# Vision transformer layer: token selection, biased attention, top-two mixture of experts

A Trainium2 kernel in raw Bass, and a series of changes to it. Each change is traced through the code, then its result is given.

The kernel runs 16 images through one layer as a software pipeline: in step i the engines project and score image i, finish the attention of image i - 1, and do the output projection, second normalisation and gate logits of image i - 2. Every four images form a gate group, for which the vector engine picks two experts per token and counts places, and GpSimd scatters routing records into `meta_dram`. After the images, 39 tiles of 128 records are gathered, passed through their expert's two matrices, and scattered to `y_dram`, from which the rows are read back and added. Each engine has its own queue; semaphores with explicit counts order reads and writes, including those between dependent vector instructions, which `gate_step` counts at 28 per group.

## The inputs

The reference program's inputs, by name, type and shape:

~~~text
x: float32 [16, 4, 128, 256]
L0_tok_w1: float32 [32, 128]
L0_tok_b1: float32 [32]
L0_tok_w2: float32 [512, 32]
L0_tok_b2: float32 [512]
L0_attn_Wq: float32 [256, 256]
L0_attn_Wk: float32 [256, 256]
L0_attn_Wv: float32 [256, 256]
L0_attn_Wo: float32 [256, 256]
L0_attn_rel_emb: float32 [32, 16]
L0_ffn_Wg: float32 [256, 8]
L0_ffn_bg: float32 [8]
L0_ffn_W1: float32 [8, 256, 1024]
L0_ffn_b1: float32 [8, 1024]
L0_ffn_W2: float32 [8, 1024, 256]
L0_ffn_b2: float32 [8, 256]
~~~

## The kernel

This version passes the check below. Parts that the changes do not touch are left out, as marked.

~~~python
from contextlib import ExitStack
import numpy as np
import concourse.bass as bass
from concourse import mybir
F32 = mybir.dt.float32
I32 = mybir.dt.int32
ALU = mybir.AluOpType
ACT = mybir.ActivationFunctionType
AX = mybir.AxisListType
P = 128
B, G, S, D = 16, 4, 128, 256
DC = D // P
HEADS, HD = 16, 16
HPC = P // HD
CH = 4
NCH = HEADS // CH
TOKH = 32
E, H, TOPK = 8, 1024, 2
HC = H // P
BUCKETS, MAX_DIST = 32, 128
LN_EPS = 1e-5
GATE_EPS = 1e-12
NG = 4
N_TOK = B * S
SLOTS = N_TOK * TOPK
TILES = SLOTS // P + E - 1
REGION = N_TOK + P
LROWS = (E * REGION + P) // P
FOLD = 16
META = 4
HIGHEST = 3.0e38
def relative_buckets():
    r = np.arange(-(S - 1), S)
    half, exact = BUCKETS // 2, BUCKETS // 4
    far = np.maximum(np.abs(r), 1).astype(np.float32) / np.float32(exact)
    far = np.log(far) / np.float32(np.log(MAX_DIST / exact)) * np.float32(half - exact)
    far = np.minimum(exact + far.astype(np.int32), half - 1)
    bucket = np.where(r > 0, half, 0) + np.where(np.abs(r) < exact, np.abs(r), far)
    return (np.arange(BUCKETS)[:, None] == bucket[None, :]).astype(np.float32)
def vit_layer_kernel(nc, x, tok_w1, tok_b1, tok_w2, tok_b2, Wq, Wk, Wv, Wo, rel_emb,
                     Wg, bg, W1, b1, W2, b2, out):
    rel_hot = nc.inline_tensor(relative_buckets(), "rel_hot").ap()
    NREL = 2 * S - 1
    rel_dram = nc.dram_tensor("rel_dram", [HEADS, NREL + 1], F32)
    xn_dram = nc.dram_tensor("xn_dram", [N_TOK, D], F32)
    meta_dram = nc.dram_tensor("meta_dram", [E * REGION + P, META], F32)
    y_dram = nc.dram_tensor("y_dram", [SLOTS + P, D], F32)
    with ExitStack() as ctx:
        def sb(name, shape, dt=F32):
            return ctx.enter_context(nc.sbuf_tensor(name, shape, dt))
        def ps(name):
            return ctx.enter_context(nc.psum_tensor(name, [P, 512], F32))
        def sem(name):
            return ctx.enter_context(nc.semaphore(name))
# ... lines 55 to 146 left out
        LGC, RKC = DC * S, DC * S + E
# ... lines 148 to 192 left out
        GATE_N = 28
        PICKS_AT = 25
        def hcol(b, n=1):
            return h_all[:, bass.ds(b * D, n * D)]
        def chunks(t, n, w):
            return t.rearrange("p (n w) -> p n w", n=n, w=w)
        def over(t, n):
            return t.unsqueeze(2).to_broadcast([t.shape[0], t.shape[1], n])
        def under(t, n):
            return t.unsqueeze(1).to_broadcast([t.shape[0], n, t.shape[1]])
        def later(b, n=0):
            return not isinstance(b, int) or b > n
        def mask_keys(eng, b, c):
            eng.wait_ge(qk_sb, b + 1)
            if later(b):
                eng.wait_ge(s_ps, NCH * b)
            eng.tensor_tensor(
                chunks(kbd[:, c * HPC * S:(c + 1) * HPC * S], HPC, S),
                under(qkT[:, (DC + c) * S:(DC + c + 1) * S], HPC), over(hmask[:, :], S), ALU.mult) \
                .then_inc(k_sb[c], 1)
        def own_wait(eng):
            eng.sem_inc(waited[eng.engine], 1)
        def part(t, a, b):
            return t.rearrange("p (g b) -> p g b", g=G)[:, :, a:b]
        block = ctx.enter_context(nc.Block())
        @block.sync
        def _(sp):
# ... lines 220 to 235 left out
            def store_xn2(b):
                sp.wait_ge(ln2, LN2_N * (b + 1))
                sp.dma_start(xn_dram.ap()[bass.ds(b * S, S), :], xn2[:, :]).then_inc(xn2_out, 16)
            with sp.Fori(0, E) as e:
# ... lines 240 to 242 left out
                for u in range(2):
                    store_xn2(2 * e + u)
            sp.wait_ge(s_min, NCH * B)
            sp.dma_start(relb[:, 0:E * D], b2.rearrange("e d -> (e d)").partition_broadcast(P)) \
                .then_inc(b2_in, 16)
            sp.wait_ge(tables_ok, 1)
            sp.wait_ge(scat, 16 * TOPK * B)
            def load_records(j):
                row = sp.value_load(tile_row[0:1, bass.ds(j, 1)], min_val=0, max_val=E * REGION)
                sp.dma_start(metas[:, bass.ds(j * META, META)],
                             meta_dram.ap()[bass.ds(row, P), :]).then_inc(metas_in, 16)
            load_records(0)
            with sp.Fori(1, TILES) as j:
                sp.wait_ge(metas_in, 16 * j)
                load_records(j)
            sp.wait_ge(y_scat, 16 * TILES)
            sp.wait_ge(hid_ps, TILES)
            y_pairs = y_dram.ap()[0:SLOTS, :].rearrange("(b p k) d -> p b (k d)", p=P, k=TOPK)
# ... lines 261 to 272 left out
        def _(pool):
# ... lines 274 to 303 left out
            def rstd_of(i, ln, n, done):
                pool.wait_ge(ln, n)
                pool.wait_ge(dv_const, 1)
                pool.tensor_tensor(rstd[i][:, :], ve[i][:, :], minus_half[:, :], ALU.pow) \
                    .then_inc(done, 1)
            def scatter_records(g, a, b):
                pool.wait_ge(pos_ok, g + 2)
                pool.wait_ge(pad_out, 16)
                own_wait(pool)
                for i in range(a, b):
                    pool.indirect_dma_start(
                        out=meta_dram.ap()[:, :],
                        out_offset=bass.IndirectOffsetOnAxis(ap=pos[:, i:i + 1], axis=0),
                        in_=meta[:, i * META:(i + 1) * META], in_offset=None).then_inc(scat, 16)
            def records_out(g):
                pool.wait_ge(scat, 16 * NG * TOPK * (g + 1))
                pool.sem_inc(recs_out, 1)
            def step(i, front=True, late=True, nxt=True, batch=None, half=0):
                if nxt:
                    rstd_of(0, ln1, LN1_N * (i + 1) + 3, ln1_pow)
                if front:
                    mask_keys(pool, i, 1)
                if late:
                    rstd_of(1, ln2, LN2_N * (i - 2) + 3, ln2_pow)
                if batch is not None:
                    scatter_records(batch, half * NG, (half + 1) * NG)
                    if half == TOPK - 1:
                        records_out(batch)
            def group(g, last=False):
                step(g * NG + 6)
                step(g * NG + 7, nxt=not last)
                step(g * NG + 8, front=not last, nxt=not last, batch=g, half=0)
                step(g * NG + 9, front=not last, nxt=not last, batch=g, half=1)
            fold_steps = [0]
            def fold_images(n):
# ... lines 339 to 343 left out
                while w >= FOLD:
                    dst = part_sums[:, :, 0:w] if w > FOLD else chunks(folded, B, FOLD)[:, n * NG:(n + 1) * NG]
                    i = pool.tensor_tensor(dst, src[:, :, 0:w], src[:, :, w:2 * w], ALU.add)
                    if w > FOLD:
                        i.then_inc(xpart, 1)
# ... lines 349 to 362 left out
            group(B // NG - 2, last=True)
            pool.wait_ge(s_ps, NCH * B)
            pool.iota(tile_no, pattern=[[1, TILES]], base=0, channel_multiplier=0,
                      allow_small_or_imprecise_dtypes=True).then_inc(gp_late, 1)
            pool.memset(incl, 1.0).then_inc(gp_late, 1)
            pool.wait_ge(gp_late, 2)
            pool.affine_select(out=incl, in_=incl, compare_op=ALU.is_ge, fill=0.0, base=0,
                               pattern=[[1, E], [-1, E]], channel_multiplier=0).then_inc(gp_late, 1)
            scatter_records(B // NG - 1, 0, NG * TOPK)
            def gather(j):
                pool.wait_ge(tok_now_ok, j + 1)
                own_wait(pool)
                pool.indirect_dma_start(
                    out=xs, out_offset=None, in_=xn_dram.ap()[:, :],
                    in_offset=bass.IndirectOffsetOnAxis(ap=tok_now[:, 0:1], axis=0)) \
                    .then_inc(x_gath, 16)
            def scatter(j):
                pool.wait_ge(y_sb, j + 2)
                own_wait(pool)
                pool.indirect_dma_start(
                    out=y_dram.ap()[:, :],
                    out_offset=bass.IndirectOffsetOnAxis(ap=dst_now[:, 0:1], axis=0),
                    in_=yout, in_offset=None).then_inc(y_scat, 16)
            pool.wait_ge(xn2_out, 16 * B)
            gather(0)
            pool.wait_ge(xsT_ps, 1)
            gather(1)
            pool.wait_ge(xsT_ps, 2)
            gather(2)
            with pool.Fori(1, TILES - 2) as j:
                pool.wait_ge(xsT_ps, j + 2)
                gather(j + 2)
                scatter(j - 1)
            scatter(TILES - 3)
            scatter(TILES - 2)
            scatter(TILES - 1)
        @block.scalar
        def _(act):
            act.dma_start(rel_hot_s, rel_hot).then_inc(relemb_in, 16)
            act.dma_start(rel_emb_s, rel_emb).then_inc(relemb_in, 16)
            act.dma_start(tok_w1_raw, tok_w1).then_inc(small_in, 16)
            act.dma_start(chunks(tok_w2_raw, G, TOKH), tok_w2.rearrange("(c g) h -> c g h", g=G)) \
                .then_inc(small_in, 16)
            act.dma_start(tb1[:, :], tok_b1.unsqueeze(1)).then_inc(small_in, 16)
# ... lines 407 to 419 left out
            def select_hidden(n, a, b):
                act.wait_ge(tokh_ps, n + 1)
                act.activation(tokh[:, a:b], psG[0:TOKH, 256 + a:256 + b], ACT.Gelu_apprx_tanh,
                               bias=tb1[:, 0:1], scale=1.0 / D).then_inc(tokh_sb, 1)
            def select_exps(n, a, b):
                act.wait_ge(tl_step, 6 * n + 3)
                act.activation(part(te, a, b), part(tl, a, b), ACT.Exp).then_inc(te_sb, 1)
            def first_group(b):
                act.wait_ge(tl_step, 6 if isinstance(b, int) and b < NG else 12)
                act.activation(hcol(b), xw2[:, bass.ds(b * (G * D), D)], ACT.Copy,
                               scale=tsel[:, bass.ds(b, 1)]).then_inc(tok_first, 1)
            def cxT_evac(b):
                act.wait_ge(cxT_ps, b + 1)
                if later(b):
                    act.wait_ge(v_ps, min(b, B) if isinstance(b, int) else b)
                if isinstance(b, int) and b > B:
                    act.wait_ge(o_ps, b - 2)
                lo = 0 if later(b, 1) else DC * S
                hi = DC * S if isinstance(b, int) and b >= B else 2 * DC * S
                act.copy(cxT[:, lo:hi], psCX[:, lo:hi]).then_inc(cxT_sb, 1)
            def qk_evac(b):
                act.wait_ge(qk_ps, b + 1)
                if later(b):
                    act.wait_ge(s_ps, NCH * b)
                act.copy(qkT[:, :], psQK[:, :]).then_inc(qk_sb, 1)
            def pT_evac(b, c):
                act.wait_ge(pT_ps, NCH * b + c + 1)
                if isinstance(b, int) and b == 0 and c < 2:
                    pass
                else:
                    act.wait_ge(pv_ps, NCH * b + c - 1)
                act.copy(pT[c % 2][:, :], psP[c % 2][:, :]).then_inc(pT_sb, 1)
            def exp(b, u, c):
                act.wait_ge(s_min, NCH * b + c + 1)
                if c == 0 and later(b, 1):
                    act.wait_ge(s_rcp, b - 1)
# ... lines 456 to 463 left out
            def v_evac(b):
                act.wait_ge(v_ps, b + 1)
                if later(b):
                    act.wait_ge(pv_ps, NCH * b)
                if later(b, 1):
                    act.wait_ge(h2_sb, b - 1)
                act.copy(v_s[:, :], psVO[:, 0:D]).then_inc(v_sb, 1)
            def x2T_evac(b):
                act.wait_ge(x2T_ps, b + 1)
                if not (isinstance(b, int) and b == 0):
                    act.wait_ge(lg_ps, b)
                act.copy(x2T[:, :], psG[:, 0:DC * S]).then_inc(x2T_sb, 1)
            def step(i, u, front=True, back=True, late=True, nxt=True, batch=None):
                if nxt:
                    first_group(i + 1)
                if back:
                    exp(i - 1, 1 - u, 2)
                if front:
                    qk_evac(i)
                if back:
                    pT_evac(i - 1, 0)
                    pT_evac(i - 1, 1)
                    exp(i - 1, 1 - u, 3)
                if batch is not None:
                    gate_exps(batch)
                if back:
                    pT_evac(i - 1, 2)
                    pT_evac(i - 1, 3)
                if front:
                    exp(i, u, 0)
                if late:
                    x2T_evac(i - 2)
                if front:
                    exp(i, u, 1)
                if back or nxt:
                    cxT_evac(i + 1)
                if front:
                    v_evac(i)
            def gate_exps(g):
                act.wait_ge(gate_exp_in, g + 1)
                act.activation(gt["e"][:, :], gt["d"][:, :], ACT.Exp).then_inc(gate_exp, 1)
            select_hidden(0, 0, NG)
            select_exps(0, 0, NG)
            first_group(0)
            cxT_evac(0)
            step(0, 0, back=False, late=False)
            step(1, 1, late=False)
            select_hidden(1, NG, B)
            step(2, 0)
            select_exps(1, NG, B)
            for i in range(3, NG + 2):
                step(i, i % 2)
            def group(g, last=False):
                step(g * NG + 6, 0, batch=g)
                step(g * NG + 7, 1, nxt=not last)
                step(g * NG + 8, 0, front=not last, nxt=not last)
                step(g * NG + 9, 1, front=not last, back=not last, nxt=not last)
            with act.Fori(0, B // NG - 2) as g:
                group(g)
            group(B // NG - 2, last=True)
            gate_exps(B // NG - 1)
            act.wait_ge(tables_ok, 1)
            def hidden_activation(j):
                e = act.value_load(tile_e[0:1, bass.ds(j, 1)], min_val=0, max_val=E - 1)
                act.wait_ge(y_ps, j + 1)
                for c in range(HC):
                    if c % 4 == 0:
                        act.wait_ge(hT_ps, 2 * j + c // 4 + 1)
                    i = act.activation(hT[:, c * P:(c + 1) * P], psP[c // 4][:, c % 4 * P:(c % 4 + 1) * P],
                                       ACT.Gelu, bias=b1T[:, bass.ds(e * HC + c, 1)])
                    if c % 4 == 3:
                        i.then_inc(hT_sb, 1)
            hidden_activation(0)
            with act.Fori(1, TILES) as j:
                hidden_activation(j)
        @block.tensor
        def _(pe):
            pe.sem_inc(y_ps, 1)
            pe.wait_ge(relemb_in, 16 * 2)
            pe.matmul(psG[0:HEADS, 0:NREL], rel_emb_s, rel_hot_s, start=True, stop=True).then_inc(rel_ps, 1)
            pe.wait_ge(gp_const, 8)
            pe.wait_ge(small_in, 16 * 11)
            pe.wait_ge(dv_const, 2)
# ... lines 547 to 560 left out
            pe.wait_ge(setup_sb, 6)
            for c in range(NCH):
                pe.matmul((psS + psP)[c][:, :], mirror, rel_mirror[:, c * 512:(c + 1) * 512],
                          start=True, stop=True).then_inc(rel_ps, 1)
            def select_hiddens(n, a, b):
                pe.wait_ge(xsum_ok, n + 1)
                pe.wait_ge(rel_sb, 1)
                pe.matmul(psG[0:TOKH, 256 + a:256 + b], w1T_tok[:, :], xsum[:, a:b], start=True, stop=True) \
                    .then_inc(tokh_ps, 1)
            def select_logits(n, a, b):
                pe.wait_ge(tokh_sb, n + 1)
                for g in range(G):
                    i = pe.matmul(psG[:, 288 + g * B + a:288 + g * B + b], w2T_tok[:, g * P:(g + 1) * P],
                                  tokh[:, a:b], start=True, stop=True)
                i.then_inc(tl_ps, 1)
            def turn_both(b):
                if later(b, 1):
                    pe.wait_ge(ctx_ok, b - 1)
                    for c in range(DC):
# ... lines 580 to 599 left out
            def project_v(b):
                if later(b):
                    pe.wait_ge(v_sb, b)
                if later(b, 2):
                    pe.wait_ge(h2_sb, b - 2)
                for ic in range(DC):
                    i = pe.matmul(psVO[:, 0:D], x1T[:, ic * S:(ic + 1) * S], wT[2][:, ic * D:(ic + 1) * D],
                                  start=(ic == 0), stop=(ic == DC - 1))
                i.then_inc(v_ps, 1)
            def scores(b, c):
# ... lines 610 to 613 left out
                else:
                    pe.wait_ge(s_min, NCH * b + c - 1)
                w = c // (NCH // DC)
                pe.matmul(psS[c % 2][:, :], qkT[:, w * S:(w + 1) * S], kbd[:, c * CH * S:(c + 1) * CH * S],
                          start=True, stop=True).then_inc(s_ps, 1)
            def context(b, u, c):
                pe.wait_ge(s_exp, NCH * b + c + 1)
                if c >= 2 or later(b):
                    pe.wait_ge(pT_sb, NCH * b + c - 1)
                pr = prob[u % 2]
                for n in range(CH):
                    h = c * CH + n
                    i = pe.transpose(psP[c % 2][:, n * S:(n + 1) * S], pr[:, h * S:(h + 1) * S], ident[:, :])
                i.then_inc(pT_ps, 1)
            def values(b, c):
                if c == 0:
                    pe.wait_ge(v_sb, b + 1)
                    pe.wait_ge(cxT_sb, min(b + 2, B + 1) if isinstance(b, int) else b + 2)
                pe.wait_ge(pT_sb, NCH * b + c + 1)
                for n in range(CH):
                    h = c * CH + n
                    i = pe.matmul(psCX[:, h * HD:(h + 1) * HD], pT[c % 2][:, n * S:(n + 1) * S],
                                  v_s[:, h * HD:(h + 1) * HD], start=True, stop=True)
                i.then_inc(pv_ps, 1)
            def out_project(b):
                pe.wait_ge(cxT_sb, b + 3)
# ... lines 640 to 659 left out
            def gate_logits(b):
                pe.wait_ge(x2T_sb, b + 1)
                for c in range(DC):
                    i = pe.matmul(psG[:, LGC:LGC + E], x2T[:, c * S:(c + 1) * S], wg_s[:, c * E:(c + 1) * E],
                                  start=(c == 0), stop=(c == DC - 1))
                i.then_inc(lg_ps, 1)
            def ranks(g, last):
                pe.wait_ge(gate_step, GATE_N * g + PICKS_AT)
                pe.wait_ge(lg_sb, last)
                pe.matmul(psG[:, RKC:RKC + NG * E], before[:, :], gt["m"][:, :], start=True, stop=False)
                pe.matmul(psG[:, RKC:RKC + NG * E], ones[:, :], gt["pre"][:, :], start=False, stop=True) \
                    .then_inc(rank_ps, 1)
            def step(i, u, front=True, back=True, late=True, nxt=True, batch=None):
                if front:
                    project_qk(i)
                if back:
                    context(i - 1, 1 - u, 0)
                    context(i - 1, 1 - u, 1)
                if late:
                    out_project(i - 2)
                if front:
                    project_v(i)
                if batch is not None:
                    ranks(batch, batch * NG + 6)
                if back:
                    values(i - 1, 0)
                    context(i - 1, 1 - u, 2)
                    values(i - 1, 1)
                if front:
                    scores(i, 0)
                if back:
                    context(i - 1, 1 - u, 3)
                    values(i - 1, 2)
                if front:
                    scores(i, 1)
                if back:
                    values(i - 1, 3)
                if late:
                    turn_xn2(i - 2, batch)
                if front:
                    scores(i, 2)
                if back or nxt:
                    turn_both(i + 1)
                if front:
                    scores(i, 3)
                if late:
                    gate_logits(i - 2)
# ... lines 707 to 718 left out
            def group(g, last=False):
                step(g * NG + 6, 0)
                step(g * NG + 7, 1, nxt=not last)
                step(g * NG + 8, 0, front=not last, nxt=not last, batch=g)
                step(g * NG + 9, 1, front=not last, back=not last, nxt=not last)
# ... lines 724 to 729 left out
            def turn_xs(j):
                pe.wait_ge(x_gath, 16 * (j + 1))
                pe.wait_ge(xsT_sb, j)
                for c in range(DC):
                    i = pe.transpose(psQK[:, c * P:(c + 1) * P], xs[:, c * P:(c + 1) * P], ident[:, :])
                i.then_inc(xsT_ps, 1)
# ... lines 736 to 744 left out
            def turn_hidden(j):
                pe.wait_ge(hid_sb, j + 1)
                pe.wait_ge(hT_sb, 2 * j)
                for c in range(HC):
                    i = pe.transpose(psP[c // 4][:, c % 4 * P:(c % 4 + 1) * P], hpre[:, c * P:(c + 1) * P],
                                     ident[:, :])
                    if c % 4 == 3:
                        i.then_inc(hT_ps, 1)
            def second(j, e):
                pe.wait_ge(hT_sb, 2 * j + 2)
                pe.wait_ge(y_step, j + 1)
                for c in range(HC):
                    i = pe.matmul(psVO[:, 0:D], hT[:, c * P:(c + 1) * P],
                                  xw2[:, bass.ds(e * (HC * D) + c * D, D)],
                                  start=(c == 0), stop=(c == HC - 1))
                i.then_inc(y_ps, 1)
            def expert(j):
                return pe.value_load(tile_e[0:1, bass.ds(j, 1)], min_val=0, max_val=E - 1)
# ... lines 763 to 779 left out
        def _(dve):
            for s in (pos_ok, y_step, y_sb):
                dve.sem_inc(s, 1)
            dve.memset(minus_half[:, :], -0.5).then_inc(dv_const, 1)
            dve.memset(ones[:, :], 1.0)
            dve.memset(seen[:, :], 0.0).then_inc(dv_const, 1)
            dve.wait_ge(gp_const, 14)
            dve.tensor_scalar(pad_slot, pad_slot, P - 1, None, ALU.bitwise_and).then_inc(pad_ok, 1)
            dve.wait_ge(pad_ok, 1)
            dve.tensor_scalar(chunks(padrecs, LROWS, META)[:, :, 2:3], pad_slot.unsqueeze(2), float(SLOTS),
                              None, ALU.add).then_inc(pad_ok, 1)
            for t in range(4):
                dve.wait_ge(setup_ps, t + 1)
# ... lines 793 to 805 left out
            def select_weights(n, a, b):
# ... lines 807 to 809 left out
                dve.wait_ge(tl_ps, n + 1)
                dve.tensor_tensor(tl_v, part(psG[:, 288:288 + G * B], a, b), over(tb2[:, :], b - a), ALU.add) \
                    .then_inc(tl_step, 1)
                dve.wait_ge(tl_step, k + 1)
# ... lines 814 to 816 left out
                dve.wait_ge(te_sb, n + 1)
                dve.tensor_reduce(tsm[:, a:b], by_image(te_v), AX.X, ALU.add).then_inc(tl_step, 1)
                dve.wait_ge(tl_step, k + 4)
                dve.reciprocal(trc[:, a:b], tsm[:, a:b]).then_inc(tl_step, 1)
# ... lines 821 to 823 left out
            def norm_stats(i, src, sm, n):
                own_wait(dve)
                dve.bn_stats(st[i][:, :], src).then_inc(sm, 1)
                dve.wait_ge(sm, n + 1)
                own_wait(dve)
                dve.bn_aggr(mv[i][:, :], st[i][:, :]).then_inc(sm, 1)
                dve.wait_ge(sm, n + 2)
                dve.tensor_scalar(ve[i][:, :], mv[i][:, 1:2], LN_EPS, None, ALU.add).then_inc(sm, 1)
            def norm_out(i, src, sm, powd, b, dst):
                dve.wait_ge(powd, b + 1)
                dve.tensor_scalar(dst, src, mv[i][:, 0:1], rstd[i][:, 0:1], ALU.subtract, ALU.mult) \
                    .then_inc(sm, 1)
            def select_groups(b):
                dve.wait_ge(tok_first, b + 1)
                for g in range(1, G):
                    if g > 1:
                        dve.wait_ge(tok_acc, (G - 1) * b + g - 1)
                    dve.scalar_tensor_tensor(out=hcol(b), in0=xw2[:, bass.ds(b * (G * D) + g * D, D)],
                                             scalar=tsel[:, bass.ds(b + g * B, 1)], in1=hcol(b),
                                             op0=ALU.mult, op1=ALU.add).then_inc(tok_acc, 1)
                dve.wait_ge(tok_acc, (G - 1) * (b + 1))
                norm_stats(0, hcol(b), ln1, LN1_N * b)
            def first_norm(b):
                if not (isinstance(b, int) and b == 0):
                    dve.wait_ge(cxT_ps, b)
                else:
                    dve.wait_ge(rel_ps, 1 + NCH)
                norm_out(0, hcol(b), ln1, ln1_pow, b, xn1[:, :])
            def biased(b, u, c):
                dve.wait_ge(s_ps, NCH * b + c + 1)
                if c == 0 and not (isinstance(b, int) and b <= 1):
                    dve.wait_ge(pT_ps, NCH * (b - 1))
                if c == 0 and not (isinstance(b, int) and b <= 1):
                    dve.wait_ge(s_exp, NCH * (b - 1))
                own_wait(dve)
                for n in range(CH):
                    h = c * CH + n
                    i = dve.tensor_tensor_reduce(
                        prob[u % 2][:, h * S:(h + 1) * S], psS[c % 2][:, n * S:(n + 1) * S],
                        relb[:, h * S:(h + 1) * S], 1.0, HIGHEST, ALU.add, ALU.min,
                        smin[:, HEADS * (u % 2) + h:HEADS * (u % 2) + h + 1])
                i.then_inc(s_min, 1)
            def normalise(b, u):
                dve.wait_ge(s_exp, NCH * (b + 1))
                if later(b):
                    dve.wait_ge(ctx_ok, b)
                dve.reciprocal(srcp[:, :], ssum[:, HEADS * u:HEADS * (u + 1)]).then_inc(s_rcp, 1)
                dve.wait_ge(s_rcp, b + 1)
                dve.wait_ge(pv_ps, NCH * (b + 1))
                if later(b):
                    dve.wait_ge(cxT_ps, b + 2)
                dve.tensor_tensor(chunks(ctx_n[:, :], HEADS, HD), chunks(psCX[:, 0:D], HEADS, HD),
                                  over(srcp[:, :], HD), ALU.mult).then_inc(ctx_ok, 1)
            def residual(b):
                dve.wait_ge(o_ps, b + 1)
                dve.wait_ge(v_ps, min(b + 3, B) if isinstance(b, int) else b + 3)
                dve.tensor_tensor(hcol(b), hcol(b), psVO[:, D:2 * D], ALU.add).then_inc(h2_sb, 1)
                dve.wait_ge(h2_sb, b + 1)
                norm_stats(1, hcol(b), ln2, LN2_N * b)
            def second_norm(b):
                if not (isinstance(b, int) and b == 0):
                    dve.wait_ge(xn2_out, 16 * b)
                    dve.wait_ge(x2T_ps, b)
                norm_out(1, hcol(b), ln2, ln2_pow, b, xn2[:, :])
            def keep_logits(b):
                dve.wait_ge(lg_ps, b + 1)
                dve.tensor_copy(lg_all[:, bass.ds(b * E, E)], psG[:, LGC:LGC + E]).then_inc(lg_sb, 1)
            def gv(n):
                return chunks(gt[n][:, :], NG, E)
            def counted(g, k0):
                k = [k0]
                def then(ins):
                    ins.then_inc(gate_step, 1)
                    k[0] += 1
                    dve.wait_ge(gate_step, GATE_N * g + k[0])
                return then, k
            def gate_inputs(g):
                then, k = counted(g, 0)
                dve.wait_ge(lg_sb, NG * (g + 1))
                if later(g):
                    dve.wait_ge(recs_out, g + 1)
                then(dve.tensor_tensor(gv("lg"), chunks(lg_all[:, bass.ds(g * (NG * E), NG * E)], NG, E),
                                       under(bg_s[:, :], NG), ALU.add))
                then(dve.tensor_reduce(gs["mx"][:, :], gv("lg"), AX.X, ALU.max))
                dve.tensor_tensor(gv("d"), gv("lg"), over(gs["mx"][:, :], E), ALU.subtract) \
                    .then_inc(gate_exp_in, 1)
                assert k[0] == 2, k
            def gates(g):
                then, k = counted(g, 2)
                dve.wait_ge(gate_exp, g + 1)
                then(dve.tensor_reduce(gs["s"][:, :], gv("e"), AX.X, ALU.add))
                then(dve.reciprocal(gs["rc"][:, :], gs["s"][:, :]))
                then(dve.tensor_tensor(gv("g"), gv("e"), over(gs["rc"][:, :], E), ALU.mult))
                assert k[0] == 5, k
            def pick(then, src, top, index, hot):
                then(dve.tensor_reduce(gs[top][:, :], gv(src), AX.X, ALU.max))
                then(dve.tensor_tensor(gv("eq"), gv(src), over(gs[top][:, :], E), ALU.is_equal))
                then(dve.tensor_tensor(gv("c"), gv("eq"), under(e_minus[:, :], NG), ALU.mult))
                then(dve.tensor_reduce(gs[index][:, :], gv("c"), AX.X, ALU.min))
                then(dve.tensor_tensor(gv(hot), under(e_minus[:, :], NG), over(gs[index][:, :], E),
                                       ALU.is_equal))
            def first_pick(g):
                then, k = counted(g, 5)
                pick(then, "g", "m1", "i1", "h1")
                assert k[0] == 10, k
            def second_pick(g):
                then, k = counted(g, 10)
                then(dve.scalar_tensor_tensor(out=gt["g2"][:, :], in0=gt["h1"][:, :], scalar=-4.0,
                                              in1=gt["g"][:, :], op0=ALU.mult, op1=ALU.add))
                pick(then, "g2", "m2", "i2", "h2")
                assert k[0] == 16, k
            def records(g):
                then, k = counted(g, 16)
                then(dve.tensor_tensor(gs["gs"][:, :], gs["m1"][:, :], gs["m2"][:, :], ALU.add))
                then(dve.tensor_scalar(gs["gm"][:, :], gs["gs"][:, :], GATE_EPS, None, ALU.max))
                then(dve.reciprocal(gs["gr"][:, :], gs["gm"][:, :]))
                rec = meta[:, :].rearrange("p (n k w) -> p n k w", n=NG, k=TOPK)
                for t, top in enumerate(("m1", "m2")):
                    dve.tensor_copy(rec[:, :, t, 0], tokid[:, bass.ds(g * NG, NG)])
                    dve.tensor_tensor(rec[:, :, t, 1], gs[top][:, :], gs["gr"][:, :], ALU.mult)
                    dve.tensor_scalar(rec[:, :, t, 2], tokid[:, bass.ds(g * NG, NG)], float(TOPK), float(t),
                                      ALU.mult, ALU.add)
                    dve.tensor_scalar(rec[:, :, t, 3], gs[top][:, :], 0.0, None, ALU.mult)
                assert k[0] == 19, k
            def picks(g):
                then, k = counted(g, 19)
                then(dve.tensor_tensor(gt["m"][:, :], gt["h1"][:, :], gt["h2"][:, :], ALU.add))
                then(dve.tensor_copy(gt["pre"][:, 0:E], seen[:, :]))
                for n in range(NG - 1):
                    then(dve.tensor_tensor(gt["pre"][:, (n + 1) * E:(n + 2) * E], gt["pre"][:, n * E:(n + 1) * E],
                                           gt["m"][:, n * E:(n + 1) * E], ALU.add))
                then(dve.tensor_tensor(seen[:, :], gt["pre"][:, (NG - 1) * E:NG * E],
                                       gt["m"][:, (NG - 1) * E:NG * E], ALU.add))
                assert k[0] == PICKS_AT, k
            def rows(g):
                then, k = counted(g, PICKS_AT)
                dve.wait_ge(rank_ps, g + 1)
                then(dve.tensor_tensor(gv("d"), chunks(psG[:, RKC:RKC + NG * E], NG, E),
                                       under(e_base[:, :], NG), ALU.add))
                dve.tensor_tensor(gt["eq"][:, :], gt["d"][:, :], gt["h1"][:, :], ALU.mult)
                then(dve.tensor_tensor(gt["c"][:, :], gt["d"][:, :], gt["h2"][:, :], ALU.mult))
                dve.tensor_reduce(gs["mx"][:, :], gv("eq"), AX.X, ALU.add)
                then(dve.tensor_reduce(gs["s"][:, :], gv("c"), AX.X, ALU.add))
                pos_v = pos[:, :].rearrange("p (n k) -> p n k", k=TOPK)
                dve.tensor_copy(pos_v[:, :, 0], gs["mx"][:, :])
                dve.tensor_copy(pos_v[:, :, 1], gs["s"][:, :]).then_inc(pos_ok, 1)
                assert k[0] == GATE_N, k
            def step(i, u, front=True, back=True, late=True, nxt=True, gate=None, pick_=None, place=None):
                if nxt:
                    select_groups(i + 1)
                if front:
                    mask_keys(dve, i, 0)
                if late:
                    residual(i - 2)
                if gate is not None:
                    gate_inputs(gate)
                if pick_ is not None:
                    second_pick(pick_)
                if place is not None:
                    rows(place)
                if late:
                    second_norm(i - 2)
                if front:
                    biased(i, u, 0)
                if gate is not None:
                    gates(gate)
                if pick_ is not None:
                    records(pick_)
                if nxt:
                    first_norm(i + 1)
                if front:
                    biased(i, u, 1)
                if back:
                    normalise(i - 1, 1 - u)
                if front:
                    biased(i, u, 2)
                    biased(i, u, 3)
                if gate is not None:
                    first_pick(gate)
                if pick_ is not None:
                    picks(pick_)
                if late:
                    keep_logits(i - 2)
            select_weights(0, 0, NG)
            select_groups(0)
            first_norm(0)
            step(0, 0, back=False, late=False)
            step(1, 1, late=False)
            dve.wait_ge(xpart_ok, B // NG - 1)
            dve.tensor_reduce(xsum[:, NG:B], chunks(folded, B, FOLD)[:, NG:B], AX.X, ALU.add) \
                .then_inc(xsum_ok, 1)
            step(2, 0)
            select_weights(1, NG, B)
            for i in range(3, NG + 2):
                step(i, i % 2)
            def group(g, last=False):
                step(g * NG + 6, 0, gate=g)
                step(g * NG + 7, 1, nxt=not last, pick_=g)
                step(g * NG + 8, 0, front=not last, nxt=not last, place=g)
                step(g * NG + 9, 1, front=not last, back=not last, nxt=not last)
            with dve.Fori(0, B // NG - 2) as g:
                group(g)
            group(B // NG - 2, last=True)
            g = B // NG - 1
            gate_inputs(g)
            gates(g)
            first_pick(g)
            second_pick(g)
            records(g)
            picks(g)
            rows(g)
            n = [0]
            def then(ins):
                ins.then_inc(cnt_step, 1)
                n[0] += 1
                dve.wait_ge(cnt_step, n[0])
# ... lines 1040 to 1042 left out
            then(dve.tensor_copy(c_n[:, :], psG[0:1, 0:E]))
            then(dve.tensor_scalar(c_i[:, :], c_n[:, :], float(P - 1), None, ALU.add))
            then(dve.tensor_scalar(c_i[:, :], c_i[:, :], 7, None, ALU.arith_shift_right))
            then(dve.tensor_copy(c_t[:, :], c_i[:, :]))
            then(dve.tensor_tensor(te_(c_w, E, E), te_(incl, E, E), under(c_t[:, :], E), ALU.mult))
            then(dve.tensor_reduce(c_end[:, :], te_(c_w, E, E), AX.X, ALU.add))
            then(dve.tensor_tensor(te_(c_ge, TILES, E), over(tile_no[:, :], E), under(c_end[:, :], TILES),
                                   ALU.is_ge))
            then(dve.tensor_tensor(te_(c_gt, TILES, E), te_(c_ge, TILES, E), under(c_t[:, :], TILES), ALU.mult))
            dve.tensor_reduce(c_e[:, :], te_(c_ge, TILES, E), AX.X, ALU.add)
            then(dve.tensor_reduce(c_pass[:, :], te_(c_gt, TILES, E), AX.X, ALU.add))
            dve.tensor_scalar(tile_e[:, :], c_e[:, :], float(E - 1), None, ALU.min)
            dve.tensor_scalar(c_ok[:, :], c_e[:, :], float(E), float(P), ALU.is_lt, ALU.mult)
            then(dve.tensor_tensor(c_in[:, :], tile_no[:, :], c_pass[:, :], ALU.subtract))
            then(dve.tensor_tensor(c_in[:, :], c_in[:, :], c_ok[:, :], ALU.mult))
            then(dve.scalar_tensor_tensor(out=c_row[:, :], in0=c_e[:, :], scalar=float(REGION), in1=c_in[:, :],
                                          op0=ALU.mult, op1=ALU.add))
            dve.tensor_copy(tile_row[:, :], c_row[:, :]).then_inc(tables_ok, 1)
            def token_numbers(j):
                dve.wait_ge(metas_in, 16 * (j + 1))
                dve.tensor_copy(tok_now[:, :], metas[:, bass.ds(j * META, 1)]).then_inc(tok_now_ok, 1)
            def xs_evac(j):
                dve.wait_ge(xsT_ps, j + 1)
                dve.wait_ge(hid_ps, j)
                dve.tensor_copy(xsT, psQK[:, 0:D]).then_inc(xsT_sb, 1)
            def hid_evac(j):
                dve.wait_ge(hid_ps, j + 1)
                dve.wait_ge(hT_ps, 2 * j)
                for n in range(2):
                    i = dve.tensor_copy(hpre[:, n * 512:(n + 1) * 512], psS[n][:, :])
                i.then_inc(hid_sb, 1)
            def result(j, e):
                dve.wait_ge(y_ps, j + 2)
                dve.wait_ge(y_sb, j + 1)
                dve.tensor_tensor(ysum, psVO[:, 0:D], relb[:, bass.ds(e * D, D)], ALU.add).then_inc(y_step, 1)
                dve.wait_ge(y_step, j + 2)
                if not (isinstance(j, int) and j == 0):
                    dve.wait_ge(y_scat, 16 * j)
                dve.tensor_copy(dst_now[:, :], metas[:, bass.ds(j * META + 2, 1)])
                dve.tensor_scalar(yout, ysum, metas[:, bass.ds(j * META + 1, 1)], None, ALU.mult) \
                    .then_inc(y_sb, 1)
            def expert(j):
                return dve.value_load(tile_e[0:1, bass.ds(j, 1)], min_val=0, max_val=E - 1)
            dve.wait_ge(tables_ok, 1)
            dve.wait_ge(b2_in, 16)
            def next_tokens(j):
                dve.wait_ge(x_gath, 16 * j)
                token_numbers(j)
# ... lines 1091 to 1111 left out
            for i in range(B // NG):
# ... lines 1113 to 1116 left out
                dve.wait_ge(pair_in[i], 16)
                dve.tensor_tensor(hv, hv, pair[:, :, 0], ALU.add).then_inc(add_step, 1)
                dve.wait_ge(add_step, i + 1)
                dve.tensor_tensor(hv, hv, pair[:, :, 1], ALU.add).then_inc(fin_ok, 1)
_INS = ['x', 'L0_tok_w1', 'L0_tok_b1', 'L0_tok_w2', 'L0_tok_b2', 'L0_attn_Wq', 'L0_attn_Wk', 'L0_attn_Wv',
        'L0_attn_Wo', 'L0_attn_rel_emb', 'L0_ffn_Wg', 'L0_ffn_bg', 'L0_ffn_W1', 'L0_ffn_b1', 'L0_ffn_W2',
        'L0_ffn_b2']
def kernel(**inputs):
# ... lines 1125 to 1128 left out
    for name in _INS:
        a = np.ascontiguousarray(inputs[name])
        arrays[f"in_{name}"] = a
        args.append(nc.dram_tensor(f"in_{name}", a.shape, mybir.dt.from_np(a.dtype), kind="ExternalInput").ap())
    args.append(nc.dram_tensor("out_0", (B, S, D), F32, kind="ExternalOutput").ap())
# ... lines 1134 to 1137 left out
~~~

## The check

Each version is built for the chip and then run in the instruction-level simulator with its race detector on. The run must end, and the outputs must be finite and agree with the reference within bounds. A version can fail by a data race (a PSUM bank conflict among them), a semaphore race, a deadlock, NaN or inf, wrong values, a read of memory that it has not written, or a refusal by the build. The simulator fills memory that was never written with NaN and refuses most reads of bytes that still belong to an earlier tile.

## Change 1, to the kernel above

~~~diff
--- before.py
+++ after.py
@@ -522,6 +522,8 @@
                 group(g)
             group(B // NG - 2, last=True)
             gate_exps(B // NG - 1)
+            act.wait_ge(pv_ps, NCH * B)
+            act.activation(pT[0][:, 0:1], minus_half[:, :], ACT.Gelu)
             act.wait_ge(tables_ok, 1)
             def hidden_activation(j):
                 e = act.value_load(tile_e[0:1, bass.ds(j, 1)], min_val=0, max_val=E - 1)
@@ -863,11 +865,12 @@
                         relb[:, h * S:(h + 1) * S], 1.0, HIGHEST, ALU.add, ALU.min,
                         smin[:, HEADS * (u % 2) + h:HEADS * (u % 2) + h + 1])
                 i.then_inc(s_min, 1)
-            def normalise(b, u):
+            def reciprocals(b, u):
                 dve.wait_ge(s_exp, NCH * (b + 1))
                 if later(b):
                     dve.wait_ge(ctx_ok, b)
                 dve.reciprocal(srcp[:, :], ssum[:, HEADS * u:HEADS * (u + 1)]).then_inc(s_rcp, 1)
+            def normalise(b):
                 dve.wait_ge(s_rcp, b + 1)
                 dve.wait_ge(pv_ps, NCH * (b + 1))
                 if later(b):
@@ -900,8 +903,6 @@
             def gate_inputs(g):
                 then, k = counted(g, 0)
                 dve.wait_ge(lg_sb, NG * (g + 1))
-                if later(g):
-                    dve.wait_ge(recs_out, g + 1)
                 then(dve.tensor_tensor(gv("lg"), chunks(lg_all[:, bass.ds(g * (NG * E), NG * E)], NG, E),
                                        under(bg_s[:, :], NG), ALU.add))
                 then(dve.tensor_reduce(gs["mx"][:, :], gv("lg"), AX.X, ALU.max))
@@ -937,6 +938,8 @@
                 then(dve.tensor_tensor(gs["gs"][:, :], gs["m1"][:, :], gs["m2"][:, :], ALU.add))
                 then(dve.tensor_scalar(gs["gm"][:, :], gs["gs"][:, :], GATE_EPS, None, ALU.max))
                 then(dve.reciprocal(gs["gr"][:, :], gs["gm"][:, :]))
+                if later(g):
+                    dve.wait_ge(recs_out, g + 1)
                 rec = meta[:, :].rearrange("p (n k w) -> p n k w", n=NG, k=TOPK)
                 for t, top in enumerate(("m1", "m2")):
                     dve.tensor_copy(rec[:, :, t, 0], tokid[:, bass.ds(g * NG, NG)])
@@ -971,36 +974,35 @@
             def step(i, u, front=True, back=True, late=True, nxt=True, gate=None, pick_=None, place=None):
                 if nxt:
                     select_groups(i + 1)
+                if gate is not None:
+                    gate_inputs(gate)
                 if front:
                     mask_keys(dve, i, 0)
+                if pick_ is not None:
+                    second_pick(pick_)
                 if late:
                     residual(i - 2)
-                if gate is not None:
-                    gate_inputs(gate)
-                if pick_ is not None:
-                    second_pick(pick_)
+                if nxt:
+                    first_norm(i + 1)
                 if place is not None:
                     rows(place)
+                if back:
+                    reciprocals(i - 1, 1 - u)
                 if late:
                     second_norm(i - 2)
                 if front:
                     biased(i, u, 0)
-                if gate is not None:
-                    gates(gate)
-                if pick_ is not None:
-                    records(pick_)
-                if nxt:
-                    first_norm(i + 1)
-                if front:
                     biased(i, u, 1)
                 if back:
-                    normalise(i - 1, 1 - u)
+                    normalise(i - 1)
                 if front:
                     biased(i, u, 2)
                     biased(i, u, 3)
                 if gate is not None:
+                    gates(gate)
                     first_pick(gate)
                 if pick_ is not None:
+                    records(pick_)
                     picks(pick_)
                 if late:
                     keep_logits(i - 2)
~~~

The change reorders the vector engine's `step`, splits `reciprocals` from `normalise`, moves the `recs_out` wait into `records`, and adds a one-column Gelu on ScalarE before the expert phase. Two things are to be checked: whether `reciprocals` can get its `s_exp` count without anything the vector engine issues later, and whether nothing written before the moved `recs_out` wait is still read by `scatter_records`.

`reciprocals(i - 1, 1 - u)` waits for `s_exp` at 4 * i. The last count belongs to `exp(i - 1, 1 - u, 3)`, whose `s_min` wait of 4 * i was met by `biased` of image i - 1 in the step before. ScalarE places only `first_group`, `exp(i - 1, 1 - u, 2)`, `qk_evac(i)` and two `pT_evac` ahead of it in that step; `gate_exps` and `exp(i, u, 0)` come after. The transposes behind those `pT_evac` precede `scores(i, 0)`. The count needs no `biased(i, ...)`.

`scatter_records` reads `pos` and `meta`. Every `meta` write stands behind the moved wait, and `rows(g)` writes `pos` after `records(g)`. Ahead of the wait, `gate_inputs(g)` rewrites `gs["mx"]`, which `rows(g - 1)` copied in step 4g + 4. Its `lg_sb` wait of 4g + 4 is met by `keep_logits` in step 4g + 5, behind that copy on a queue that is strict FIFO (the Trainium skill, "PSUM — Partial Sum Buffer").

The new Gelu waits for `pv_ps` at 64, when all `values` matmuls have read `pT`. The order of the `gate_step` increments is unchanged.

Verdict: it passes the check.

Result: the version passed the check.

## Change 2, on top of change 1

~~~diff
--- before.py
+++ after.py
@@ -522,8 +522,6 @@
                 group(g)
             group(B // NG - 2, last=True)
             gate_exps(B // NG - 1)
-            act.wait_ge(pv_ps, NCH * B)
-            act.activation(pT[0][:, 0:1], minus_half[:, :], ACT.Gelu)
             act.wait_ge(tables_ok, 1)
             def hidden_activation(j):
                 e = act.value_load(tile_e[0:1, bass.ds(j, 1)], min_val=0, max_val=E - 1)
~~~

The change removes ScalarE's wait on `pv_ps` and the one-column Gelu into `pT[0]` that stood before the wait on `tables_ok`. Two things are to be checked: whether the remaining waits on `tables_ok`, `y_ps` and `hT_ps` order the writes of `hT` after every earlier access to its bytes, and whether no later instruction needs the value or the ordering that the removed lines gave.

`tables_ok` is raised by the copy into `tile_row`, which the vector engine issues after all its attention work. Earlier on that queue `normalise(15)` waits for `pv_ps` at 4 * 16 = 64, the count of the removed wait. So `tables_ok` already tells ScalarE that every `values` matmul has read `pT`, and each of those waited on `pT_sb`, hence on the `context` transposes out of `prob`. Within the expert phase `y_ps` starts at 1 and `second(j - 1)` brings it to j + 1, so tile j overwrites `hT` after the matmuls of tile j - 1 have read it. `hT_ps` at 2j + 1 and 2j + 2 orders the reads of `psP` after its transposes.

The removed activation carried no `then_inc`, so no count changes. Its output was column 0 of `pT[0]`, whose readers had all finished. It made an early use of the Gelu table; the Trainium skill, "ScalarE: Activation LUTs", states that the compiler back end puts a load before every activation that needs one, so `hidden_activation` still gets its table. Both places hold.

Verdict: it passes the check.

Result: the version passed the check.

## Change 3, on top of change 1

~~~diff
--- before.py
+++ after.py
@@ -382,7 +382,7 @@
                 pool.indirect_dma_start(
                     out=y_dram.ap()[:, :],
                     out_offset=bass.IndirectOffsetOnAxis(ap=dst_now[:, 0:1], axis=0),
-                    in_=yout, in_offset=None).then_inc(y_scat, 16)
+                    in_=yout, in_offset=None, compute_op=ALU.add).then_inc(y_scat, 16)
             pool.wait_ge(xn2_out, 16 * B)
             gather(0)
             pool.wait_ge(xsT_ps, 1)
~~~

The change makes the indirect DMA in `scatter` add `yout` to the addressed rows of `y_dram` instead of overwriting them. Two things are to be checked: whether every row of `y_dram` that `dst_now` names holds a written zero before its first addition, and whether additions to a row named by more than one tile are ordered through `y_scat` and leave right values in the rows read back.

`y_dram` is created by `nc.dram_tensor("y_dram", [SLOTS + P, D], F32)` with 4224 rows, and `scatter` is its writer. In the version it starts from, the first access to a row is an overwrite, which needs no earlier contents. With `compute_op=ALU.add` the first access reads the row, adds `yout` and writes the sum. A token's two slots are 2 * token and 2 * token + 1, by `float(TOPK), float(t)`, so each of the 4096 slot rows gets one addition, onto memory that was never written. The simulator fills such memory with NaN, and NaN plus `yout` is NaN.

The additions themselves are ordered. `result(j)` waits for `y_scat` at 16 * j before it rewrites `dst_now` and `yout`, and `scatter(j)` waits for the `y_sb` that `result(j)` raises. Rows shared between tiles are the padding rows from `SLOTS` up, outside `y_dram.ap()[0:SLOTS, :]`.

After `sp.wait_ge(y_scat, 16 * TILES)` every row behind `y_pairs` is NaN. On a chip the sums would carry leftover contents instead.

Verdict: it produces NaN or inf.

Result: the version produced NaN or inf.

~~~text
NonfiniteError: y_dram has 262144 nan elements, 100%
~~~
